# A change to a kernel

A Trainium2 kernel in Tile. Each change is traced through the code before it is run; then its result is given, and at the end why.

## The inputs

The reference program's inputs, by name, type and shape:

~~~text
x: float32 [16, 1024, 128]
adj: int32 [16, 1024, 1024]
L0_gnn_W: float32 [128, 128]
L0_gnn_a: float32 [256, 1]
L1_gnn_W: float32 [8, 128, 16]
L1_gnn_a: float32 [8, 32, 1]
L2_gnn_rel_weights: float32 [8, 128, 128]
L2_gnn_self_w: float32 [128, 128]
L2_gnn_self_b: float32 [128]
L2_gnn_ln_gamma: float32 [128]
L2_gnn_ln_beta: float32 [128]
L3_gnn_W: float32 [4, 128, 32]
~~~

## The kernel

This version passes the check below. Parts that the changes do not touch are left out, as marked.

~~~python
import math
from contextlib import ExitStack
import concourse.bass as bass
import concourse.tile as tile
from concourse import bass_isa, mybir
from concourse._compat import with_exitstack
from concourse.masks import make_identity
F32 = mybir.dt.float32
BF16 = mybir.dt.bfloat16
I32 = mybir.dt.int32
AF = mybir.ActivationFunctionType
ALU = mybir.AluOpType
AX = mybir.AxisListType
PSUM = bass.MemoryType.PSUM
P = 128
# ... lines 16 to 42 left out
):
    nc = tc.nc
    B, N, F = x.shape
    NB = N // P
    HB = NB // 2
    H1, _, D1 = w1.shape
    H3, _, D3 = w3.shape
    assert F == P and N == 2 * HALF and NB == 8
    assert (H1, D1, H3, D3) == (8, 16, 4, 32) and w0.shape[1] == P and w2.shape[1:] == (P, P)
# ... lines 52 to 59 left out
    const = ctx.enter_context(tc.tile_pool(name="bconst", bufs=1))
    dram = ctx.enter_context(tc.tile_pool(name="bdram", bufs=2, space=bass.MemoryType.DRAM))
    wk_pool = ctx.enter_context(tc.tile_pool(name="bwk", bufs=2, space=PSUM))
    acc1_pool = ctx.enter_context(tc.tile_pool(name="bacc1", bufs=2, space=PSUM))
    acc3_pool = ctx.enter_context(tc.tile_pool(name="bacc3", bufs=2, space=PSUM))
    def psum2(name):
        return wk_pool.tile([P, 2 * HALF], F32, tag="wk", name=name)
# ... lines 67 to 77 left out
    w1c = const.tile([P, P + 2 * H1], F32, name="w1c")
# ... lines 79 to 81 left out
    nc.sync.dma_start(out=w1c[:, :P].rearrange("p (h o) -> p h o", h=H1), in_=w1.rearrange("h f o -> f h o"))
    nc.sync.dma_start(out=w2c[:, P:], in_=w2[1])
    nc.sync.dma_start(out=w3c.rearrange("p (h d) -> p h d", h=H3), in_=w3.rearrange("h f d -> f h d"))
# ... lines 85 to 88 left out
    with tc.tile_pool(name="bprep", bufs=1) as prep:
# ... lines 90 to 102 left out
        a1_bc = prep.tile([P, H1, 2, D1], F32, name="b_a1_bc")
# ... lines 104 to 107 left out
        t1 = prep.tile([P, 2, H1, D1], F32, name="b_t1")
        for k in range(2):
            nc.vector.tensor_tensor(
                t1[:, k], a1_bc[:, :, k, :], w1c[:, :P].rearrange("p (h o) -> p h o", h=H1), ALU.mult
            )
        nc.vector.tensor_reduce(w1c[:, P:], t1.rearrange("p k h d -> p (k h) d"), AX.X, ALU.add)
    m_pool = ctx.enter_context(tc.tile_pool(name="bm", bufs=3 * NB))
    r_pool = ctx.enter_context(tc.tile_pool(name="br", bufs=2))
    zp = ctx.enter_context(tc.tile_pool(name="bz", bufs=8))
    z3p = ctx.enter_context(tc.tile_pool(name="bz3", bufs=4))
    nat = ctx.enter_context(tc.tile_pool(name="bnat", bufs=1))
    sb = ctx.enter_context(tc.tile_pool(name="bsb", bufs=1))
    small = ctx.enter_context(tc.tile_pool(name="bsm", bufs=2))
    squares = const.tile([P, B * NB], F32, name="squares")
    degrees = const.tile([P, B * NB, 1], F32, name="degrees")
    hh1s = [const.tile([P, NB, H1 * W1 + PAD1], F32, name=f"hh1_{n}") for n in range(2)]
    hh3 = const.tile([P, NB, H3 * W3 + PAD3], F32, name="hh3")
    y2 = const.tile([P, NB, 3 * P + 2], BF16, name="y2")
    for t in hh1s:
        nc.vector.memset(t[:, :, H1 * W1 :], 0.0)
    nc.vector.memset(hh3[:, :, : H3 * W3].rearrange("p k (h c) -> p k h c", c=W3)[:, :, :, D3:], 1.0)
    nc.vector.memset(hh3[:, :, H3 * W3 :], 0.0)
# ... lines 130 to 135 left out
    def products(xT, w, name):
        ps = psum2(name)
        cols = w.shape[1]
# ... lines 139 to 142 left out
                rhs=w,
                start=True,
                stop=True,
            )
        return ps.rearrange("p (k c) -> p k c", c=SLOT)[:, :, :cols]
    def turned(x_nat, chunk, name):
        pt = psum2(f"pt{name}_{chunk}")
        transposes(pt, [x_nat[:, chunk * HB + k, :] for k in range(HB)])
        xT = sb.tile([P, HALF], F32, tag="xTc", bufs=2, name=f"xT{name}_{chunk}")
# ... lines 152 to 172 stand in the diff
        for k in range(NB):
            nc.scalar.activation(
                y[:, k, :], y[:, k, :], AF.Identity, bias=shift[:, k : k + 1], scale=rstd[:, k : k + 1]
            )
            if k % 4 == 3:
                yield cost(DVE=0.1, ACT=1.7)
    def rows_everywhere(r, count, name):
        pt = psum2(f"rT_{name}")
        nc.tensor.transpose(pt[: count * NB, :P], r, ident)
        rT = sb.tile([H1 * NB, P], F32, tag="rT", name=f"rT_{name}")[: count * NB, :]
        nc.scalar.copy(rT, pt[: count * NB, :P])
        kept = dram.tile([count, N], F32, tag=f"r{count}", name=f"rows_{name}")
# ... lines 185 to 190 stand in the diff
        t = m_pool.tile([P, N], BF16, tag="m", name=f"m_{b}_{j}")
        nc.gpsimd.dma_start(out=t, in_=adjT[b, j * P : (j + 1) * P, :])
        graphs[b]["m"].append(t)
    def load_xT(b):
        graphs[b]["xT"] = t = sb.tile([P, N], F32, tag="xTa", name=f"xT0_{b}")
        nc.sync.dma_start(out=t, in_=xT_in[b])
    def load_x(b):
        graphs[b]["x"] = t = nat.tile([P, NB, P], F32, tag="x0", name=f"x0_{b}")
        nc.sync.dma_start(out=t, in_=natural(x[b]))
    def before0(b):
        G = graphs[b]
# ... lines 202 to 207 stand in the diff
        s, t = hd[:, :, P], hd[:, :, P + 1]
        top = small.tile([P, 1], F32, tag="top0", name=f"top0_{b}")
        nc.vector.tensor_reduce(top, t, AX.X, ALU.max)
        yield cost(DVE=0.2)
        top = over_partitions(top, bass_isa.ReduceOp.max, f"t0_{b}")
        yield cost(POOL=2)
        rel = small.tile([P, NB], F32, tag="rel0", name=f"rel0_{b}")
        nc.vector.tensor_scalar(rel, t, top, None, ALU.subtract)
        r = small.tile([P, NB], F32, tag="r0", name=f"r0_{b}")
        nc.vector.tensor_scalar(r, s, top, 0.0, ALU.add, ALU.max)
        yield cost(DVE=0.4)
        nc.scalar.activation(r, r, AF.Exp, scale=-(1.0 - SLOPE))
        G["q0"] = small.tile([P, NB], F32, tag="q0", name=f"q0_{b}")
# ... lines 221 to 226 stand in the diff
        yield cost(PE=0.2, ACT=0.3)
        for k in range(NB):
            nc.scalar.activation(hd[:, k, :P], hd[:, k, :P], AF.Copy, scale=hd[:, k, P : P + 1])
            if k % 4 == 3:
                yield cost(ACT=1.5)
        G["hd"] = hd
    def layer0(b):
        G = graphs[b]
        hd = G["hd"]
        y = nat.tile([P, NB, P], F32, tag="x1", bufs=2, name=f"x1_{b}")
        for half in range(2):
# ... lines 238 to 253 left out
            ready = []
            for j in range(NB):
                if j % 2 == 0:
                    zz = zp.tile([P, 2, HALF], F32, tag="z", name=f"z0_{b}_{half}_{j}")
                z = zz[:, j % 2, :]
                nc.vector.scalar_tensor_tensor(
                    z,
                    in0=G["R0"][:, cols],
                    scalar=G["q0"][:, j : j + 1],
                    in1=G["m"][j][:, cols],
                    op0=ALU.max,
                    op1=ALU.mult,
                )
# ... lines 267 to 273 stand in the diff
                if at < 3:
                    yield cost(PE=1.0, gate="DVE")
            for n in range(2):
                rd = small.tile([P, 2, 1], F32, tag="rd0", name=f"b_rd0_{b}_{half}_{n}")
                nc.vector.reciprocal(rd, av[n][:, :, P : P + 1])
                for k in range(2):
                    nc.scalar.activation(
                        y[:, half * HB + 2 * n + k, :], av[n][:, k, :P], AF.Relu, scale=rd[:, k, :]
                    )
            yield cost(DVE=0.3, PE=1.0, ACT=1.5, gate="DVE")
        G["x1"] = y
    def after0(b):
        G = graphs[b]
        y = G["x1"]
        nc.vector.tensor_tensor(y, y, G["x"], ALU.add)
        yield cost(DVE=1.3)
        yield from layernorm(y, f"0_{b}")
    def before1(b):
# ... lines 292 to 302 stand in the diff
            yield cost(PE=1.1, ACT=0.9)
        if b + 1 < B:
            load_xT(b + 1)
        top = small.tile([P, H1], F32, tag="top1", name=f"b_top1_{b}")
        nc.vector.tensor_reduce(top, e[:, :, H1:].rearrange("p k h -> p h k"), AX.X, ALU.max)
# ... lines 308 to 316 stand in the diff
        nc.vector.tensor_scalar(r, r, 0.0, None, ALU.max)
        yield cost(DVE=0.7)
        nc.scalar.activation(r, r, AF.Exp, scale=-(1.0 - SLOPE))
        G["q1"] = small.tile([P, NB, H1], F32, tag="q1", name=f"q1_{b}")
# ... lines 321 to 326 stand in the diff
        nc.vector.tensor_tensor(
            heads[:, :, :, :D1],
            heads[:, :, :, :D1],
            heads[:, :, :, D1:].to_broadcast([P, NB, H1, D1]),
            ALU.mult,
        )
        yield cost(DVE=1.3)
        G["ready1"] = True
    def load_rows(b, g):
        R = r_pool.tile([P, G1, N], F32, tag="R", name=f"R1_{b}_{g}")
        nc.sync.dma_start(
            out=R.rearrange("p c n -> p (c n)"),
            in_=graphs[b]["rows"][g * G1 : (g + 1) * G1, :].rearrange("h n -> (h n)").partition_broadcast(P),
        )
        graphs[b][f"R{g}"] = R
    def layer1(b, g):
        G = graphs[b]
# ... lines 344 to 358 left out
        ready = None
        for j in range(NB):
            zs = []
            for c in range(G1):
                z = zp.tile([P, N], F32, tag="z", name=f"b_z1_{b}_{g}_{j}_{c}")
                h = g * G1 + c
                nc.vector.scalar_tensor_tensor(
                    z,
                    in0=R[:, c, :],
                    scalar=G["q1"][:, j, h : h + 1],
                    in1=G["m"][j],
                    op0=ALU.max,
                    op1=ALU.mult,
                )
                zs.append(z)
# ... lines 374 to 384 stand in the diff
        if g == 0:
            G["x2"] = nat.tile([P, NB, P], F32, tag="x2", bufs=2, name=f"b_x2_{b}")
        oT = zp.tile([P, 2 * HALF], F32, tag="z", name=f"b_oT1_{b}_{g}")
# ... lines 388 to 393 stand in the diff
        def share(pt):
            pn = blocks(pt).rearrange("p k (c w) -> p k c w", c=G1)
            rd = small.tile([P, NB, G1, 1], F32, tag="rd1", name=f"b_rd1_{b}_{g}")
            nc.vector.reciprocal(rd, pn[:, :, :, D1 : D1 + 1])
            nc.vector.tensor_tensor(
                G["x2"].rearrange("p k (h d) -> p k h d", h=H1)[:, :, g * G1 : (g + 1) * G1, :],
                pn[:, :, :, :D1],
# ... lines 401 to 406 stand in the diff
    handed = [None]
    def due(now=False):
        while later:
# ... lines 410 to 418 stand in the diff
        e = nat.tile([P, NB, P], F32, tag="x0", name=f"e_{b}")
        nc.scalar.activation(e, o, AF.Exp)
        nc.vector.scalar_tensor_tensor(o, in0=o, scalar=0.0, in1=G["x1"], op0=ALU.max, op1=ALU.add)
        yield cost(ACT=1.1, DVE=1.3)
        nc.vector.scalar_tensor_tensor(o, in0=e, scalar=1.0, in1=o, op0=ALU.min, op1=ALU.add)
        yield cost(DVE=1.3)
        yield from layernorm(o, f"1_{b}")
        G["x2_done"] = True
    def layer2(b):
        G = graphs[b]
        x2, m = G["x2"], G["m"]
        total = G["x3"] = nat.tile([P, NB, P], F32, tag="x3", bufs=2, name=f"b_x3_{b}")
# ... lines 431 to 438 stand in the diff
            rest = sb.tile([P, HB, P], F32, tag="rest", name=f"b_rest_{b}_{chunk}")
            nc.vector.tensor_tensor(rest, ps[:, :, P:], hi[:, ks, :], ALU.subtract)
# ... lines 441 to 452 stand in the diff
                for j in range(NB):
                    for n, part in enumerate((y2[:, j, : P + 1], mid[:, j, :], lo[:, j, :])):
                        nc.tensor.matmul(
                            ps[:, k, : part.shape[1]],
                            lhsT=m[j][:, rows_i],
                            rhs=part,
                            start=j == 0 and n == 0,
                            stop=j == NB - 1 and n == 2,
                            skip_group_check=True,
                        )
                if k < HB - 1:
                    yield cost(PE=1.4)
            ks = slice(half * HB, (half + 1) * HB)
            deg = degrees[:, b * NB + half * HB : b * NB + (half + 1) * HB, :]
            nc.vector.tensor_scalar(deg, ps[:, :, P : P + 1], 1e-6, None, ALU.max)
            rd = small.tile([P, HB, 1], F32, tag="rd2", name=f"b_rd2_{b}_{half}")
            nc.vector.reciprocal(rd, deg)
# ... lines 470 to 475 stand in the diff
        for j in range(HB):
            missing(b, j)
        yield from layernorm(total, f"2a_{b}")
        for j in range(HB, NB):
            missing(b, j)
        nc.vector.tensor_tensor(total, total, rows["gamma"].unsqueeze(1).to_broadcast([P, NB, P]), ALU.mult)
        yield cost(DVE=1.3)
        nc.vector.tensor_tensor(total, total, rows["beta"].unsqueeze(1).to_broadcast([P, NB, P]), ALU.add)
        yield cost(DVE=1.3)
        nc.vector.scalar_tensor_tensor(total, in0=total, scalar=0.0, in1=x2, op0=ALU.max, op1=ALU.add)
        yield cost(DVE=1.3)
        yield from layernorm(total, f"2b_{b}")
        G["x3_done"] = True
    def missing(b, j):
        m = graphs[b]["m"][j]
        at = b * NB + j
        nc.scalar.activation(m, m, AF.Square, bias=neg_one, accum_out=squares[:, at : at + 1])
    def layer3(b):
        G = graphs[b]
        x3, gaps = G["x3"], G["m"]
# ... lines 496 to 503 stand in the diff
                nc.tensor.matmul(ps[:, at], lhsT=xT[:, at], rhs=w3c, start=True, stop=True)
            nc.tensor.matmul(ps[:, HALF:], lhsT=w3c, rhs=xT, start=True, stop=True)
            nc.scalar.copy(
                heads[:, chunk * HB : (chunk + 1) * HB],
                ps[:, :HALF].rearrange("p (k h d) -> p k h d", k=HB, h=H3),
            )
            nc.scalar.copy(whT[:, chunk * HALF : (chunk + 1) * HALF], ps[:, HALF:])
            yield cost(PE=1.8, ACT=1.1)
# ... lines 512 to 518 stand in the diff
        yield cost(DVE=1.4)
        bound = over_partitions(bound, bass_isa.ReduceOp.max, f"3_{b}")
        low = small.tile([P, 1], F32, tag="low", name=f"b_low_{b}")
        yield cost(POOL=2)
        nc.vector.tensor_scalar(low, bound, -S3, EXP_ROOM, ALU.mult, ALU.add)
        nc.vector.tensor_scalar(low, low, 0.0, None, ALU.min)
        yield cost(DVE=0.3)
        for half in range(2):
            cols = slice(half * HALF, (half + 1) * HALF)
            av = [psum1(acc3_pool, f"b_av3_{b}_{half}_{g}") for g in range(2)]
            def weighted(j, zs):
                for h in range(H3):
                    c = 64 * (h % 2)
                    nc.tensor.matmul(
                        av[h // 2][c : c + 64, :],
                        lhsT=hh3[:, j, W3 * h : W3 * h + 64],
                        rhs=zs[h // 2][:, h % 2, :],
                        start=j == 0,
                        stop=j == NB - 1,
# ... lines 538 to 543 stand in the diff
                        sc[h // 2][:, (h % 2) * HALF : (h % 2 + 1) * HALF],
                        lhsT=far,
                        rhs=gaps[j][:, cols],
                        start=True,
                        stop=False,
                    )
                for h in range(H3):
                    rows_h = slice(h * D3, (h + 1) * D3)
                    nc.tensor.matmul(
# ... lines 553 to 565 left out
                if ready:
                    weighted(*ready)
                    if half == 1 and b + 3 < B:
                        load_adj(b + 3, j - 1)
                    yield cost(PE=1.9, gate="PE")
                ready = j, zs
            weighted(*ready)
            if half == 1 and b + 3 < B:
                load_adj(b + 3, NB - 1)
            yield cost(PE=1.9)
            oT = z3p.tile([P, 2 * HALF], F32, tag="z3", name=f"b_oT3_{b}_{half}")
# ... lines 577 to 582 stand in the diff
            rd = small.tile([P, 2 * HB, 2, 1], F32, tag="rd3", name=f"b_rd3_{b}_{half}")
            yield cost(PE=1.0)
            nc.vector.reciprocal(rd, pn[:, :, :, D3 : D3 + 1])
            o = sb.tile([P, HB, H3, D3], F32, tag="o3", name=f"b_o3_{b}_{half}")
            for g in range(2):
                of_g = slice(g * HB, (g + 1) * HB)
                nc.vector.tensor_tensor(
                    o[:, :, 2 * g : 2 * g + 2, :],
                    pn[:, of_g, :, :D3],
# ... lines 592 to 607 stand in the diff
        graphs[0]["y0"] = True
        for b in range(B):
            yield from until(lambda: "ready1" in graphs[b])
            load_rows(b, 1)
            yield from layer1(b, 0)
            if b + 1 < B:
                yield from until(lambda: len(graphs[b + 1].get("m", [])) == NB and "hd" in graphs[b + 1])
# ... lines 615 to 621 stand in the diff
            for j in range(NB):
                load_adj(b, j)
        yield from before0(0)
        for b in range(B + 1):
            if b < B:
                yield from until(lambda: "y0" in graphs[b])
                yield from after0(b)
                yield from before1(b)
            if b:
                yield from until(lambda: "o11" in graphs[b - 1])
                yield from last1(b - 1)
            if b + 1 < B:
# ... lines 634 to 640 stand in the diff
            yield from until(lambda: "x3_done" in graphs[b])
            yield from layer3(b)
    def together(*works):
        engine = {}
        at = {w: 0.0 for w in works}
        waiting = set()
        idle = 0
        while at:
            if len(waiting) == len(at):
                waiting.clear()
                idle += 1
                assert idle < 9, "every part waits for another"
            w = min((w for w in at if w not in waiting), key=lambda w: at[w] + behind.get(w, 0.0))
            step = next(w, "end")
            if step is None:
                waiting.add(w)
                continue
            idle = 0
            if step == "end":
                now = at.pop(w)
            else:
                us, gate = step
                now = at[w]
                for e, t in us.items():
                    engine[e] = max(engine.get(e, 0.0), now) + t
                at[w] = max(engine[e] - (LAG if gate and e != gate else 0.0) for e in us)
            for v in waiting:
                at[v] = max(at[v], now)
# ... lines 669 to 675 stand in the diff
    more = small.tile([P, 1], F32, tag="more", name="b_more")
    nc.vector.tensor_tensor(more, both[:, 0:1], both[:, 1:2], ALU.add)
    nc.vector.tensor_scalar(more, more, -float(B * NB * N), None, ALU.add)
    more = over_partitions(more, bass_isa.ReduceOp.add, "wrong")
    nc.vector.tensor_scalar(wrong, more, 0.5, None, ALU.is_gt)
@with_exitstack
def tile_general(
    ctx: ExitStack,
    tc: tile.TileContext,
# ... lines 685 to 697 left out
):
    nc = tc.nc
    B, N, F = x.shape
    NB = N // P
    HB = NB // 2
    H1, _, D1 = w1.shape
    H3, _, D3 = w3.shape
    R = w2.shape[0]
    assert F == P and N == 2 * HALF and NB == 8
    assert (H1, D1, H3, D3) == (8, 16, 4, 32) and w0.shape[1] == P and w2.shape[1:] == (P, P)
    G1 = 4
    S3 = 1.0 / math.sqrt(D3)
    const = ctx.enter_context(tc.tile_pool(name="const", bufs=1))
    dram = ctx.enter_context(tc.tile_pool(name="dram", bufs=1, space=bass.MemoryType.DRAM))
    wk_pool = ctx.enter_context(tc.tile_pool(name="wk", bufs=2, space=PSUM))
    acc1_pool = ctx.enter_context(tc.tile_pool(name="acc1", bufs=2, space=PSUM))
    acc_pool = ctx.enter_context(tc.tile_pool(name="acc", bufs=2, space=PSUM))
    def psum2(name):
        return wk_pool.tile([P, 2 * HALF], F32, tag="wk", name=name)
# ... lines 717 to 724 left out
    w1_sb = const.tile([P, H1, D1], F32, name="w1_sb")
# ... lines 726 to 728 left out
    w3_sb = const.tile([P, H3, D3], F32, name="w3_sb")
# ... lines 730 to 736 left out
    wa1 = const.tile([P, 2 * H1], F32, name="wa1")
    with tc.tile_pool(name="prep", bufs=1) as prep:
# ... lines 739 to 751 left out
        a1_bc = prep.tile([P, H1, 2, D1], F32, name="a1_bc")
# ... lines 753 to 756 left out
        t1 = prep.tile([P, 2, H1, D1], F32, name="t1")
# ... lines 758 to 762 left out
    wa1_bc = const.tile([P, H1, P], F32, name="wa1_bc")
    nc.vector.tensor_copy(wa1_bc, wa1[:, :H1].unsqueeze(2).to_broadcast([P, H1, P]))
# ... lines 765 to 782 left out
    def few_columns(pool, xT, w, cols, tag):
# ... lines 784 to 792 left out
        got = pool.tile([P, NB, cols], F32, tag=f"few{cols}", name=f"few_{tag}")
        nc.vector.tensor_copy(got.rearrange("p k c -> p (k c)"), ps[:, : NB * cols])
        return got
# ... lines 796 to 801 left out
    def over_partitions(pool, v, op, tag):
        got = pool.tile(list(v.shape), F32, tag=f"all{v.shape[1]}", name=f"all_{tag}")
        nc.gpsimd.partition_all_reduce(got, v, P, op)
        return got
    def layernorm(pool, small, y, tag, out_tag="nat"):
        stats = small.tile([P, NB, 6], F32, tag="stats", name=f"stats_{tag}")
        mv = small.tile([P, NB, 2], F32, tag="mv", name=f"mv_{tag}")
        for k in range(NB):
            nc.vector.bn_stats(stats[:, k, :], y[:, k, :])
            nc.vector.bn_aggr(mv[:, k, :], stats[:, k, :])
        rstd = small.tile([P, NB], F32, tag="rstd", name=f"rstd_{tag}")
        nc.vector.tensor_scalar(rstd, mv[:, :, 1], EPS, None, ALU.add)
        nc.gpsimd.tensor_tensor(rstd, rstd, neg_half, ALU.pow)
        got = pool.tile([P, NB, P], F32, tag=out_tag, name=f"ln_{tag}")
        for k in range(NB):
            nc.vector.tensor_scalar(
                got[:, k, :], y[:, k, :], mv[:, k, 0:1], rstd[:, k : k + 1], ALU.subtract, ALU.mult
            )
        return got
    x1_hbm = []
    with (
        tc.tile_pool(name="adj0", bufs=2 * NB) as adj_pool,
        tc.tile_pool(name="p0", bufs=2) as p_pool,
        tc.tile_pool(name="sb0", bufs=2) as sb,
        tc.tile_pool(name="sm0", bufs=2) as small,
    ):
        def layer0(b):
# ... lines 829 to 840 left out
            rel = small.tile([P, NB], F32, tag="rel", name=f"rel_{b}")
            nc.vector.tensor_scalar(rel, t, tmax, None, ALU.subtract)
            q = small.tile([P, NB], F32, tag="q", name=f"q_{b}")
            nc.scalar.activation(q, rel, AF.Exp, scale=1.0 - SLOPE)
            d = small.tile([P, NB], F32, tag="d", name=f"d_{b}")
            nc.scalar.activation(d, rel, AF.Exp, scale=SLOPE)
# ... lines 847 to 892 left out
    adj_pool = ctx.enter_context(tc.tile_pool(name="adj", bufs=8))
    sb = ctx.enter_context(tc.tile_pool(name="sb", bufs=2))
    nat1 = ctx.enter_context(tc.tile_pool(name="nat1", bufs=3))
    nat = ctx.enter_context(tc.tile_pool(name="nat", bufs=4))
    zp = ctx.enter_context(tc.tile_pool(name="z", bufs=5))
    small = ctx.enter_context(tc.tile_pool(name="sm", bufs=2))
# ... lines 899 to 912 left out
    def layer1(b, got):
        x1 = nat1.tile([P, NB, P], F32, tag="nat", name=f"x1in_{b}")
        nc.sync.dma_start(out=x1, in_=natural(x1_hbm[b]))
        xT = transposed(sb, x1, f"1_{b}", tag="xT1", bufs=1)
        e = few_columns(small, xT, wa1, 2 * H1, f"e1_{b}")
        top = small.tile([P, 2 * H1], F32, tag="top1", name=f"top1_{b}")
        nc.vector.tensor_reduce(top, e.rearrange("p k c -> p c k"), AX.X, ALU.max)
        top = over_partitions(small, top, bass_isa.ReduceOp.max, f"e1_{b}")
        both = small.tile([P, H1], F32, tag="both", name=f"both_{b}")
        nc.vector.tensor_tensor(both, top[:, :H1], top[:, H1:], ALU.add)
# ... lines 923 to 926 left out
        hh = sb.tile([P, NB, H1, 2 * D1], F32, tag="hh", name=f"hh1_{b}")
        nc.vector.tensor_copy(hh[:, :, :, :D1], h.rearrange("p k (h o) -> p k h o", h=H1))
        nc.gpsimd.memset(hh[:, :, :, D1:], 1.0)
        kind = sb.tile([P, NB, N], BF16, tag="kind", name=f"kind_{b}")
        o = nat1.tile([P, NB, H1, D1], F32, tag="nat", name=f"o1_{b}")
        for half in range(2):
            cols = slice(half * HALF, (half + 1) * HALF)
            e_i = []
            for g in range(2):
                eg = sb.tile([P, G1, HALF], F32, tag="ei", bufs=3, name=f"ei_{b}_{half}_{g}")
# ... lines 937 to 959 left out
            ready = None
            for j in range(NB):
# ... lines 962 to 967 left out
                for g in range(2):
                    z = zp.tile([P, G1, HALF], F32, tag="z", name=f"z1_{b}_{half}_{j}_{g}")
                    for c in range(G1):
                        at = H1 + g * G1 + c
# ... lines 972 to 991 left out
                    if ready:
                        weighted(*ready)
                    ready = j, g, z
                    yield
            weighted(*ready)
# ... lines 997 to 1014 left out
        got["x2"], got["kind"] = layernorm(nat, small, m, f"1_{b}"), kind
    def layer2(b, x2, kind, got):
# ... lines 1017 to 1038 left out
        def add_means(r, half, parts, mask):
            for k0 in range(0, HB, 2):
                ps = psum1(acc_pool, f"av2_{b}_{r}_{half}_{k0}").rearrange("p (k c) -> p k c", k=2)
                for k in range(2):
                    rows_i = slice((k0 + k) * P, (k0 + k + 1) * P)
                    steps = [(j, n) for j in range(NB) for n in ((0, 1, 2) if j == 0 else (1, 2, 0))]
                    for at, (j, n) in enumerate(steps):
                        part = parts[n][:, j, :]
                        nc.tensor.matmul(
                            ps[:, k, : part.shape[1]],
# ... lines 1049 to 1061 left out
        ready = None
        for r in range(1, R):
            parts = values(r)
            for half in range(2):
                mask = of_relation(r, half)
                if ready:
                    add_means(*ready)
                ready = r, half, parts, mask
                yield
        add_means(*ready)
# ... lines 1072 to 1075 left out
        got["x3"] = layernorm(nat, small, n, f"2b_{b}")
        yield
    def layer3(b, x3, kind):
        xT = transposed(sb, x3, f"3_{b}")
        w = w3_sb.rearrange("p h d -> p (h d)")
        wh = project(xT, w, f"wh_{b}").rearrange("p k (h d) -> p k h d", h=H3)
        hh = sb.tile([P, NB, H3, 2 * D3], F32, tag="hh", name=f"hh3_{b}")
        nc.vector.tensor_copy(hh[:, :, :, :D3], wh)
        nc.gpsimd.memset(hh[:, :, :, D3:], 1.0)
        sq = nat.tile([P, NB, H3, D3], F32, tag="nat", name=f"sq_{b}")
        nc.gpsimd.tensor_tensor(sq, hh[:, :, :, :D3], hh[:, :, :, :D3], ALU.mult)
        norms = small.tile([P, NB * H3], F32, tag="norms", name=f"norms_{b}")
        nc.vector.tensor_reduce(norms, sq.rearrange("p k h d -> p (k h) d"), AX.X, ALU.add)
        bound = small.tile([P, 1], F32, tag="bound3", name=f"bound3_{b}")
        nc.vector.tensor_reduce(bound, norms, AX.X, ALU.max)
# ... lines 1091 to 1093 left out
        whT = sb.tile([P, N], F32, tag="whT", bufs=1, name=f"whT_{b}")
        nc.scalar.copy(whT, spread(w, xT, f"whT_{b}"))
        o = nat.tile([P, NB, H3, D3], F32, tag="nat", name=f"o3_{b}")
        for half in range(2):
            cols = slice(half * HALF, (half + 1) * HALF)
            av = [psum1(acc_pool, f"av3_{b}_{half}_{g}") for g in range(2)]
            def weighted(j, z):
                for h in range(H3):
# ... lines 1102 to 1109 left out
            ready = None
            for j in range(NB):
                z = zp.tile([P, H3, HALF], F32, tag="z", name=f"z3_{b}_{half}_{j}")
# ... lines 1113 to 1126 left out
                nc.vector.scalar_tensor_tensor(
                    z,
                    in0=kind[:, j, cols].unsqueeze(1).to_broadcast([P, H3, HALF]),
# ... lines 1130 to 1134 left out
                if ready:
                    weighted(*ready)
                ready = j, z
                yield
            weighted(*ready)
# ... lines 1140 to 1153 left out
    def layers23(b, got):
        yield from layer2(b, got["x2"], got["kind"], got)
        yield from layer3(b, got["x3"], got["kind"])
    def in_turn(*works):
        works = list(works)
        while works:
            works = [w for w in works if next(w, works) is not works]
    graphs = [{} for _ in range(B)]
    in_turn(layer1(0, graphs[0]))
    for b in range(B):
        next_1 = [layer1(b + 1, graphs[b + 1])] if b + 1 < B else []
        in_turn(*next_1, layers23(b, graphs[b]))
@with_exitstack
def tile_adj_resnorm(ctx: ExitStack, tc: tile.TileContext, x, adjT, *weights_and_out, xT):
    nc = tc.nc
    verdict = ctx.enter_context(tc.tile_pool(name="verdict", bufs=1))
# ... lines 1170 to 1188 left out
def kernel(**inputs):
    import numpy as np
    import concourse.bacc as bacc
    from concourse.bass_utils import run_bass_kernel_spmd
    nc = bacc.Bacc("TRN2", target_bir_lowering=False, num_devices=1)
    arrays, args = {}, []
    def given(name, a):
        a = np.ascontiguousarray(a)
        arrays[f"in_{name}_dram"] = a
        return nc.dram_tensor(f"in_{name}_dram", a.shape, mybir.dt.from_np(a.dtype), kind="ExternalInput").ap()
# ... lines 1199 to 1203 left out
    args.append(nc.dram_tensor("out_dram", x.shape, F32, kind="ExternalOutput").ap())
# ... lines 1205 to 1208 left out
~~~

## The check

Each version is built for the chip and then run in the instruction-level simulator with its race detector on. The run must end, and the outputs must be finite and agree with the reference within bounds. A version can fail by a data race, a semaphore race, a deadlock, NaN or inf, wrong values, a read of memory that it has not written, or a refusal by the build. The simulator fills memory that was never written with NaN and refuses most reads of bytes that still belong to an earlier tile. Tile gives a tile its slot at its first write; tiles of one tag take their slots in the order in which the code first writes them, while other ready work may be reordered; a deadlock over slots is found when the kernel is built.

## Change 1, to the kernel above

~~~diff
--- before.py
+++ after.py
@@ -152,21 +152,21 @@
         nc.scalar.copy(xT, pt[:, :HALF])
         return xT
     def over_partitions(v, op, tag):
-        got = small.tile(list(v.shape), F32, tag=f"all{v.shape[1]}", name=f"b_all_{tag}")
+        got = small.tile(list(v.shape), F32, tag=f"all{v.shape[1]}", bufs=4, name=f"b_all_{tag}")
         nc.gpsimd.partition_all_reduce(got, v, P, op)
         return got
     def layernorm(y, tag):
-        stats = small.tile([P, NB, 6], F32, tag="stats", name=f"b_stats_{tag}")
-        mv = small.tile([P, NB, 2], F32, tag="mv", name=f"b_mv_{tag}")
+        stats = small.tile([P, NB, 6], F32, tag="stats", bufs=4, name=f"b_stats_{tag}")
+        mv = small.tile([P, NB, 2], F32, tag="mv", bufs=4, name=f"b_mv_{tag}")
         for k in range(NB):
             nc.vector.bn_stats(stats[:, k, :], y[:, k, :])
             nc.vector.bn_aggr(mv[:, k, :], stats[:, k, :])
         yield cost(DVE=3.6)
-        rstd = small.tile([P, NB], F32, tag="rstd", name=f"b_rstd_{tag}")
+        rstd = small.tile([P, NB], F32, tag="rstd", bufs=4, name=f"b_rstd_{tag}")
         nc.vector.tensor_scalar(rstd, mv[:, :, 1], EPS, None, ALU.add)
         nc.gpsimd.tensor_tensor(rstd, rstd, neg_half, ALU.pow)
         yield cost(DVE=0.2, POOL=2.2)
-        shift = small.tile([P, NB], F32, tag="shift", name=f"b_shift_{tag}")
+        shift = small.tile([P, NB], F32, tag="shift", bufs=4, name=f"b_shift_{tag}")
         nc.vector.scalar_tensor_tensor(
             shift, in0=mv[:, :, 0], scalar=-1.0, in1=rstd, op0=ALU.mult, op1=ALU.mult
         )
@@ -185,6 +185,13 @@
         nc.sync.dma_start(out=kept.rearrange("h (k p) -> (h k) p", p=P), in_=rT)
         return kept
     graphs = [{} for _ in range(B)]
+    held = [0]
+    def until(ready):
+        while not ready():
+            yield None
+    turns = [0]
+    def room(count=1, turn=0):
+        yield from until(lambda: held[0] + count <= 2 and turns[0] + turn <= 2)
     def load_adj(b, j):
         if j == 0:
             graphs[b]["m"] = []
@@ -202,6 +209,7 @@
         load_x(b)
         hd = hh1s[b % 2]
         for chunk in range(2):
+            yield from room()
             ps = products(G["xT"][:, chunk * HALF : (chunk + 1) * HALF], w0c, f"h0_{b}_{chunk}")
             nc.scalar.copy(hd[:, chunk * HB : (chunk + 1) * HB, : P + 2], ps)
             yield cost(PE=1, ACT=0.7)
@@ -221,6 +229,7 @@
         nc.scalar.activation(G["q0"], rel, AF.Exp, scale=1.0 - SLOPE)
         nc.scalar.activation(hd[:, :, P], rel, AF.Exp, scale=SLOPE)
         yield cost(ACT=0.7)
+        yield from room()
         kept = rows_everywhere(r, 1, f"0_{b}")
         G["R0"] = sb.tile([P, N], F32, tag="R0", name=f"R0_{b}")
         nc.sync.dma_start(out=G["R0"], in_=kept.rearrange("h n -> (h n)").partition_broadcast(P))
@@ -267,7 +276,7 @@
                 ready.append((j, z))
                 if len(ready) > 4:
                     weighted(*ready.pop(0))
-                due()
+                yield from due()
                 yield cost(DVE=0.75, PE=1.0 * (j >= 4), gate="DVE")
             for at, one in enumerate(ready):
                 weighted(*one)
@@ -292,11 +301,15 @@
         G = graphs[b]
         hh = G["hh1"] = hh1s[b % 2]
         heads = hh[:, :, : H1 * W1].rearrange("p k (h c) -> p k h c", c=W1)
-        e = small.tile([P, NB, 2 * H1], F32, tag="e1", name=f"e1_{b}")
+        e = small.tile([P, NB, 2 * H1], F32, tag="e1", bufs=1, name=f"e1_{b}")
         for chunk in range(2):
             ks = slice(chunk * HB, (chunk + 1) * HB)
+            yield from room(turn=1)
+            turns[0] += 1
             xT = turned(G["x1"], chunk, f"1_{b}")
             yield cost(PE=0.6, ACT=0.6)
+            yield from room()
+            turns[0] -= 1
             ps = products(xT, w1c, f"h1_{b}_{chunk}")
             nc.scalar.copy(heads[:, ks, :, :D1], ps[:, :, :P].rearrange("p k (h o) -> p k h o", h=H1))
             nc.scalar.copy(e[:, ks, :], ps[:, :, P:])
@@ -308,9 +321,9 @@
         yield cost(DVE=0.3)
         top = over_partitions(top, bass_isa.ReduceOp.max, f"e1_{b}")
         yield cost(POOL=2)
-        rel = small.tile([P, NB, H1], F32, tag="rel1", name=f"rel1_{b}")
+        rel = small.tile([P, NB, H1], F32, tag="rel1", bufs=1, name=f"rel1_{b}")
         nc.vector.tensor_tensor(rel, e[:, :, H1:], top.unsqueeze(1).to_broadcast([P, NB, H1]), ALU.subtract)
-        r = small.tile([P, H1, NB], F32, tag="r1", name=f"r1_{b}")
+        r = small.tile([P, H1, NB], F32, tag="r1", bufs=1, name=f"r1_{b}")
         nc.vector.tensor_tensor(
             r, e[:, :, :H1].rearrange("p k h -> p h k"), top.unsqueeze(2).to_broadcast([P, H1, NB]), ALU.add
         )
@@ -321,6 +334,7 @@
         nc.scalar.activation(G["q1"], rel, AF.Exp, scale=1.0 - SLOPE)
         nc.scalar.activation(heads[:, :, :, D1], rel, AF.Exp, scale=SLOPE)
         yield cost(ACT=0.8)
+        yield from room()
         G["rows"] = rows_everywhere(r.rearrange("p h k -> p (h k)"), H1, f"1_{b}")
         load_rows(b, 0)
         yield cost(PE=0.2, ACT=0.3)
@@ -374,11 +388,13 @@
                 behind = c == 1 and ready
                 if behind:
                     weighted(*ready)
-                due()
+                yield from due()
                 yield cost(DVE=1.3, PE=1.9 * bool(behind), gate="DVE")
             ready = j, zs
         weighted(*ready)
         yield cost(PE=1.9, gate="DVE")
+        if b >= 2:
+            yield from until(lambda: "x3_done" in graphs[b - 2])
         after1(b, g, av)
     def after1(b, g, av):
         G = graphs[b]
@@ -388,6 +404,7 @@
         for half in range(2):
             nc.scalar.copy(oT[:, half * HALF : (half + 1) * HALF], av[half])
         def turn():
+            held[0] += 1
             pt = psum2(f"b_pb1_{b}_{g}")
             transposes(pt, [oT[:, k * P : (k + 1) * P] for k in range(NB)])
             return pt
@@ -401,6 +418,7 @@
                 rd.to_broadcast([P, NB, G1, D1]),
                 ALU.mult,
             )
+            held[0] -= 1
             G[f"o1{g}"] = True
         later.extend([3, turn, 2, share])
     later = []
@@ -410,9 +428,10 @@
             if not now and later[0] > 0:
                 later[0] -= 1
                 return
+            if handed[0] is None:
+                yield from room()
             later.pop(0)
-            made = later.pop(0)(*([handed[0]] if handed[0] is not None else []))
-            handed[0] = made
+            handed[0] = later.pop(0)(*([] if handed[0] is None else [handed[0]]))
     def last1(b):
         G = graphs[b]
         o = G["x2"]
@@ -431,8 +450,13 @@
         hi, mid, lo = y2[:, :, :P], y2[:, :, P + 2 : 2 * P + 2], y2[:, :, 2 * P + 2 :]
         for chunk in range(2):
             ks = slice(chunk * HB, (chunk + 1) * HB)
+            yield from room(turn=1)
+            turns[0] += 1
             xT = turned(x2, chunk, f"2_{b}")
             yield cost(PE=0.6, ACT=0.6)
+            yield from room()
+            turns[0] -= 1
+            held[0] += 1
             ps = products(xT, w2c, f"h2_{b}_{chunk}")
             nc.scalar.copy(hi[:, ks, :], ps[:, :, P:])
             yield cost(PE=1.8, ACT=0.6)
@@ -441,12 +465,15 @@
             nc.vector.tensor_tensor(
                 total[:, ks, :], ps[:, :, :P], rows["b"].unsqueeze(1).to_broadcast([P, HB, P]), ALU.add
             )
+            held[0] -= 1
             yield cost(DVE=1.4)
             nc.scalar.copy(mid[:, ks, :], rest)
             yield cost(ACT=0.6)
             nc.vector.tensor_tensor(lo[:, ks, :], rest, mid[:, ks, :], ALU.subtract)
             yield cost(DVE=0.7)
         for half in range(2):
+            yield from room()
+            held[0] += 1
             ps = psum2(f"b_av2_{b}_{half}").rearrange("p (k c) -> p k c", c=SLOT)
             for k in range(HB):
                 rows_i = slice((half * HB + k) * P, (half * HB + k + 1) * P)
@@ -470,6 +497,7 @@
             agg = sb.tile([P, HB, P], F32, tag="rest", name=f"agg_{b}_{half}")
             for k in range(HB):
                 nc.scalar.activation(agg[:, k, :], ps[:, k, :P], AF.Copy, scale=rd[:, k, :])
+            held[0] -= 1
             yield cost(PE=1.4, DVE=0.4, ACT=1.5)
             nc.vector.tensor_tensor(total[:, ks, :], total[:, ks, :], agg, ALU.add)
             yield cost(DVE=0.8)
@@ -496,8 +524,12 @@
         heads = hh3[:, :, : H3 * W3].rearrange("p k (h c) -> p k h c", c=W3)[:, :, :, :D3]
         whT = sb.tile([P, N], F32, tag="whT", name=f"b_whT_{b}")
         for chunk in range(2):
+            yield from room(turn=1)
+            turns[0] += 1
             xT = turned(x3, chunk, f"3_{b}")
             yield cost(PE=0.6, ACT=0.6)
+            yield from room()
+            turns[0] -= 1
             ps = psum2(f"h3_{b}_{chunk}")
             for k in range(HB):
                 at = slice(k * P, (k + 1) * P)
@@ -512,7 +544,7 @@
         sq = z3p.tile([P, NB, H3, D3], F32, tag="z3", name=f"b_sq_{b}")
         nc.scalar.activation(sq, heads, AF.Square)
         yield cost(ACT=1.1)
-        norms = small.tile([P, NB * H3], F32, tag="norms", name=f"b_norms_{b}")
+        norms = small.tile([P, NB * H3], F32, tag="norms", bufs=1, name=f"b_norms_{b}")
         nc.vector.tensor_reduce(norms, sq.rearrange("p k h d -> p (k h) d"), AX.X, ALU.add)
         bound = small.tile([P, 1], F32, tag="bound3", name=f"b_bound3_{b}")
         nc.vector.tensor_reduce(bound, norms, AX.X, ALU.max)
@@ -538,6 +570,7 @@
                     )
             ready = None
             for j in range(NB):
+                yield from room(2)
                 sc = [psum2(f"b_sc_{b}_{half}_{j}_{g}") for g in range(2)]
                 for h in range(H3):
                     nc.tensor.matmul(
@@ -577,6 +610,8 @@
             for g in range(2):
                 nc.scalar.copy(oT[:, g * HALF : (g + 1) * HALF], av[g])
             yield cost(ACT=1.2)
+            yield from room()
+            held[0] += 1
             pt = psum2(f"b_pb3_{b}_{half}")
             transposes(pt, [oT[:, k * P : (k + 1) * P] for k in range(NB)])
             pn = blocks(pt).rearrange("p m (c w) -> p m c w", c=2)
@@ -592,16 +627,15 @@
                     rd[:, of_g].to_broadcast([P, HB, 2, D3]),
                     ALU.mult,
                 )
+            held[0] -= 1
             ks = slice(half * HB, (half + 1) * HB)
             nc.vector.tensor_tensor(x3[:, ks, :], x3[:, ks, :], o.rearrange("p k h d -> p k (h d)"), ALU.add)
             yield cost(DVE=1.9)
         yield from layernorm(x3, f"3_{b}")
         nc.sync.dma_start(out=natural(out[b]), in_=x3)
+        G["out_done"] = True
     def cost(gate=None, **us):
         return us, gate
-    def until(ready):
-        while not ready():
-            yield None
     def first_layers():
         yield from until(lambda: "hd" in graphs[0])
         yield from layer0(0)
@@ -615,7 +649,7 @@
                 yield from layer0(b + 1)
                 graphs[b + 1]["y0"] = True
             yield from layer1(b, 1)
-        due(now=True)
+        yield from due(now=True)
     def between():
         load_xT(0)
         for b in range(min(3, B)):
@@ -634,7 +668,7 @@
                 yield from before0(b + 1)
     def second_layers():
         for b in range(B):
-            yield from until(lambda: "x2_done" in graphs[b])
+            yield from until(lambda: "x2_done" in graphs[b] and (b < 2 or "out_done" in graphs[b - 2]))
             yield from layer2(b)
     def last_layers():
         for b in range(B):
@@ -669,7 +703,8 @@
             waiting.clear()
     first = first_layers()
     behind = {first: 0.0}
-    together(last_layers(), second_layers(), between(), first)
+    with tc.manual_schedule():
+        together(last_layers(), second_layers(), between(), first)
     both = small.tile([P, 2], F32, tag="both", name="b_both")
     nc.vector.tensor_reduce(both[:, 0:1], squares, AX.X, ALU.add)
     nc.vector.tensor_reduce(both[:, 1:2], degrees.rearrange("p n c -> p (n c)"), AX.X, ALU.add)
~~~

### Trace

**1. The diff, hunk by hunk.**
- `over_partitions`, `layernorm`: tags `all1`, `all8`, `stats`, `mv`, `rstd`, `shift` go from 2 slots to 4.
- `held`, `turns`, `room` are added; `until` moves up unchanged.
- `before0`, `before1`, `layer2`, `layer3`, `due`: `room` before each `psum2` (tag `wk`, 2 slots of 2 banks). `turns` counts live `xTc` tiles (2 slots).
- `e1`, `rel1`, `r1`, `norms` go to 1 slot.
- `due` becomes a generator; its three printed callers use `yield from`.
- `layer1` waits for `x3_done` of `b - 2` before `after1` (tag `x2`, 2 slots).
- `second_layers` waits for `out_done` of `b - 2` (tag `x3`, 2 slots).
- `together` runs inside `tc.manual_schedule()`.

**2. What the last hunk demands.** The name suggests that instructions keep the order in which the code writes them. Then a tile's first write is safe if its slot's old tile has had every access written already. Otherwise the new write precedes, in the written order, something it waits for, and that can close a ring. So each tag shared over a yield must be counted. If the builder still reorders, the demand is weaker.

**3. Tag `wk`.** Tiles that live over a yield:
- `layer2`, products: `held[0] += 1`, `psum2`, one yield, the last read in the `total[:, ks, :]` add, then `held[0] -= 1`.
- `layer2`, means: incremented before `b_av2`, three yields at k = 0, 1, 2, the last read in the `agg` loop, then decremented.
- `layer3`, `b_pb3`: incremented, one yield, reads by `reciprocal` and both `tensor_tensor`, then decremented.
- `turn` increments and `share` decrements after its last read.

Tiles in `before0`, `before1`, `turned`, `rows_everywhere` and `h3` are written and read with no yield between, so they need only `held <= 1` at that moment. `room()` tests `held[0] + 1 <= 2` and returns without a yield between test and allocation. The case held = 1 plus one short tile uses both slots. A second short tile takes the slot of the first, since slots come from a free set; the held tile does not block it.

For `sc`, two tiles follow `room(2)`, so held = 0. Lines 553 to 565, which finish the score matmuls and produce `zs`, are left out. Whether they yield before the last read of `sc` cannot be seen. The printed lines yield only after `zs` exists.

**4. Does a holder of `held` ever wait?** `layer2` and `layer3` holders yield only costs. In `first_layers`, `later = [3, turn, 2, share]`: calls 1 to 3 of `due` bring 3 to 0, call 4 runs `turn` and lowers 2 to 1, call 5 gives 0, call 6 runs `share`. The next `layer0` has 16 calls and the next `layer1` has 32, so all six fall inside one loop with no `until` in it. `if handed[0] is None` skips `room` before `share`. For the last graph `due(now=True)` runs both in one pass: room, `turn`, then `share`. `share` returns None, so `handed[0]` resets. No holder waits, hence `room(2)` eventually sees held = 0.

**5. Tag `xTc`.** `turns[0] += 1` stands directly before `turned` in three generators. After the second `room()`, `turns[0] -= 1` is followed by the matmuls that read `xT`, with no yield. With two turns held the third generator stops at `turns[0] + 1 <= 2`. Turn holders wait only for `held`, whose holders never wait. The cycle does not form.

**6. Tags `x2` and `x3`.** `x2` of graph 0 is last read by the `max, add` near the end of `layer2(0)`, before `x3_done`. Graph 2 needs that slot at its first `share`, which follows `until(... "x3_done" in graphs[0])`. `x3` of graph 2 follows `out_done` of graph 0, set after the output DMA is written.

Could these waits close a ring? At b = 2, `first_layers` has made its 32 `due` calls, so `o11` of graph 1 exists and nothing is held. `layer2(0)` needs only `x2_done` of 0, from `last1(0)`, which `between` reached after `o11` of 0, set in `layer1(1, 0)`. `layer3(0)` then needs only `x3_done` of 0. It loads graph 3, which `layer0(3)` waits for. The ring stays open.

**7. The other long-lived tags.**
- `x1` (2): `layer0(b+2)` needs `hd` of b+2, made by `before0(b+2)` after `last1(b)`, the last reader of `x1` of b.
- `x0` (1): `x0_1`, `after0(1)`, `e_0`, `x0_2` all lie in `between`, in that order.
- `R` (2): `before1(b+1)` follows `y0` of b+1, after `layer1(b, 0)`. `load_rows(b+1, 1)` follows `layer1(b, 1)`.
- `q1` (2): graphs b and b+1 overlap only.
- `q0` (2), `R0` (1): `before0(b+1)` comes after `y0` of b.
- `m` (24): `load_adj(b + 3, j - 1)` is at half 1, after the matmuls on `gaps[j-1]`; `missing(b, j)` ended inside `layer2`.
- `z` (8): at c = 1, four old tiles plus two new are live before `weighted`, making 6. `oT` lives over at most the next four tiles of tag `z`, before any old group exists beside it: 5 at most. A wait in `due` allocates nothing.
- `z3` (4): two old and two new; `sq` is already reduced and `oT` comes after the last `weighted`.

**8. The tags set to 1.** `e1` is last read by `r`. `rel1` is last read by the third `Exp`, and `r1` by the transpose in `rows_everywhere`. All are inside one `before1`, which only `between` runs. `norms` is read by the next reduce in `layer3`. No overlap exists.

**9. The tags set to 4.** `layernorm` runs in three generators, each with one set live, so 3 of 4 slots. `all1` has two users, `top0` and `bound`. Extra bytes: 384 + 128 + 64 + 64 + 64 + 8 = 712. Saved: 512 + 256 + 256 + 128 = 1152. SBUF use does not grow before padding.

**10. Reused constant buffers.** `before0(b+1)` overwrites `hh1s[(b+1) % 2]`, last read by `layer1(b-1, 1)`. It follows `until("o11" in graphs[b - 1])`, so those reads are written earlier. `y2` and `hh3` each belong to one generator. Semaphores are all generated from these accesses.

**11. Can `assert idle < 9` fire?** A flag set just before a None step (`x3_done`, then `until` for b+1) does not clear `waiting`. The set then fills, is cleared, and the waiter proceeds with idle at 1 or 2. A real step sets idle to 0. Nine fruitless rounds would need a true ring, and steps 4 to 6 found none.

**12. Queues in written order.** A `load_adj` on the GpSimd queue can stall behind readers of an old `m` tile and delay `partition_all_reduce`. Those readers are written earlier, and each waits only on earlier instructions, so the wait graph points backwards. The Trainium skill's SBUF page says that a SWDGE DMA can be held up while VectorE holds the shared port; this is delay, not a cycle.

**13. Weighing.** No fault is found. The riskiest new access is a short `wk` tile beside a held one; `held[0] + count <= 2`, tested without a yield before the allocation, closes it. What stays open is the unseen piece after `sc` and the behaviour of the manual schedule. The forecast is that this version builds, ends and agrees with the reference.

Verdict before the run: it passes the check (chance of passing: 86 in 100).

### Result

The version passed the check. It also gave the right result on a Trainium2 chip.

## Why change 1 passed

A near version deadlocked:

~~~text
DeadlockException: Deadlock detected!
Tile m_3_4_2554 (needed by I-2555, InstDMACopy from kernel.py::192) is waiting for a slot of tag 'm' of pool 'bm' (bufs=24); all of that tag's slots are held by m_0_4_162, m_0_5_164, m_0_6_166, m_0_7_168, m_1_0_170, m_1_1_172, m_1_2_174, m_1_3_176, m_1_4_178, m_1_5_180, m_1_6_182, m_1_7_184, m_2_0_186, m_2_1_188, m_2_2_190, m_2_3_192, m_2_4_194, m_2_5_196, m_2_6_198, m_2_7_200, m_3_0_2231, m_3_1_2310, m_3_2_2376, m_3_3_2476.
Tile b_sc_0_1_4_1_2419 (needed by I-2422, InstMatmult from kernel.py::543) is waiting for a slot of tag 'wk' of pool 'bwk' (bufs=2); all of that tag's slots are held by b_av2_1_0_2337, b_sc_0_1_4_0_2418.
[cut]
~~~

From that version to this one (the hunks that bear on the fault; 13 others are left out):

~~~diff
--- before.py
+++ after.py
@@ -186,4 +186,11 @@
         return kept
     graphs = [{} for _ in range(B)]
+    held = [0]
+    def until(ready):
+        while not ready():
+            yield None
+    turns = [0]
+    def room(count=1, turn=0):
+        yield from until(lambda: held[0] + count <= 2 and turns[0] + turn <= 2)
     def load_adj(b, j):
         if j == 0:
@@ -389,4 +405,5 @@
             nc.scalar.copy(oT[:, half * HALF : (half + 1) * HALF], av[half])
         def turn():
+            held[0] += 1
             pt = psum2(f"b_pb1_{b}_{g}")
             transposes(pt, [oT[:, k * P : (k + 1) * P] for k in range(NB)])
@@ -402,4 +419,5 @@
                 ALU.mult,
             )
+            held[0] -= 1
             G[f"o1{g}"] = True
         later.extend([3, turn, 2, share])
@@ -411,7 +429,8 @@
                 later[0] -= 1
                 return
+            if handed[0] is None:
+                yield from room()
             later.pop(0)
-            made = later.pop(0)(*([handed[0]] if handed[0] is not None else []))
-            handed[0] = made
+            handed[0] = later.pop(0)(*([] if handed[0] is None else [handed[0]]))
     def last1(b):
         G = graphs[b]
@@ -432,6 +451,11 @@
         for chunk in range(2):
             ks = slice(chunk * HB, (chunk + 1) * HB)
+            yield from room(turn=1)
+            turns[0] += 1
             xT = turned(x2, chunk, f"2_{b}")
             yield cost(PE=0.6, ACT=0.6)
+            yield from room()
+            turns[0] -= 1
+            held[0] += 1
             ps = products(xT, w2c, f"h2_{b}_{chunk}")
             nc.scalar.copy(hi[:, ks, :], ps[:, :, P:])
@@ -442,4 +466,5 @@
                 total[:, ks, :], ps[:, :, :P], rows["b"].unsqueeze(1).to_broadcast([P, HB, P]), ALU.add
             )
+            held[0] -= 1
             yield cost(DVE=1.4)
             nc.scalar.copy(mid[:, ks, :], rest)
@@ -448,4 +473,6 @@
             yield cost(DVE=0.7)
         for half in range(2):
+            yield from room()
+            held[0] += 1
             ps = psum2(f"b_av2_{b}_{half}").rearrange("p (k c) -> p k c", c=SLOT)
             for k in range(HB):
@@ -471,4 +498,5 @@
             for k in range(HB):
                 nc.scalar.activation(agg[:, k, :], ps[:, k, :P], AF.Copy, scale=rd[:, k, :])
+            held[0] -= 1
             yield cost(PE=1.4, DVE=0.4, ACT=1.5)
             nc.vector.tensor_tensor(total[:, ks, :], total[:, ks, :], agg, ALU.add)
@@ -539,4 +571,5 @@
             ready = None
             for j in range(NB):
+                yield from room(2)
                 sc = [psum2(f"b_sc_{b}_{half}_{j}_{g}") for g in range(2)]
                 for h in range(H3):
@@ -578,4 +611,6 @@
                 nc.scalar.copy(oT[:, g * HALF : (g + 1) * HALF], av[g])
             yield cost(ACT=1.2)
+            yield from room()
+            held[0] += 1
             pt = psum2(f"b_pb3_{b}_{half}")
             transposes(pt, [oT[:, k * P : (k + 1) * P] for k in range(NB)])
@@ -593,4 +628,5 @@
                     ALU.mult,
                 )
+            held[0] -= 1
             ks = slice(half * HB, (half + 1) * HB)
             nc.vector.tensor_tensor(x3[:, ks, :], x3[:, ks, :], o.rearrange("p k h d -> p k (h d)"), ALU.add)
~~~

The rule is Tile's, as the build message shows: a tile waits until a slot of its tag is free, and `wk` has `bufs=2`. The place most easily broken is `layer3`, which opens two `sc` tiles at once while the other works also use `wk`.

In the near version `layer2(1)` opened `b_av2_1_0` and yielded between its k blocks with nothing counted. `layer3(0)` then wrote `b_sc_0_1_4_0` into the other slot, and `b_sc_0_1_4_1` found none. The message names exactly these two holders. The likely closing of the ring is that the matmuls finishing `b_av2_1_0`, or its later readers, stand after the blocked score matmul in the written order; the message is cut, so it does not show this. The `m` line looks like a consequence: `m_0_4` is still read by the blocked scores of j = 4, so `m_3_4` cannot take its slot.

Here `layer2` does `held[0] += 1` before `b_av2` and `held[0] -= 1` after the `agg` reads. `yield from room(2)` demands held = 0 before both `sc` tiles, with no yield between test and allocation. `room()` leaves one slot for short tiles beside a held one. No holder waits for room, so the count returns to zero.

The trace in hindsight. The forecast was right. Steps 3 and 4 decided it: tiles held over a yield are counted, and holders never wait. One side count is false. Step 9 says "`all1` has two users, `top0` and `bound`"; there are three, since the closing `over_partitions(more, bass_isa.ReduceOp.add, "wrong")` also has shape [P, 1]. It runs after `together`, so 4 slots still suffice. The 712 and 1152 bytes recount correctly.

Step 2 guessed what `manual_schedule` does. Step 3 left open whether lines 553 to 565 yield before the last read of `sc`; the pass shows only that whatever stands there causes no deadlock in this build. The chip run was correct too.

To carry over. When several generators share a two-slot PSUM tag in a hand-ordered schedule, list every tile that lives over a yield, and check that a place opening two tiles at once waits until none is held and that no holder itself waits for room.
